# A change to a kernel

A Trainium2 kernel in raw Bass. Each change is traced through the code before it is run; then its result is given, and at the end why.

## The inputs

The reference program's inputs, by name, type and shape:

~~~text
x: float32 [4, 256, 256]
ctx_2048: float32 [4, 64, 256]
itok_BxS_0_1023: int32 [4, 256]
L0_xattn_ln_w: float32 [256]
L0_xattn_ln_b: float32 [256]
L0_xattn_wq: float32 [2048, 256]
L0_xattn_wq_scale: float32 []
L0_xattn_q_in_scale: float32 [256]
L0_xattn_wqx: float32 [2048, 256]
L0_xattn_wqx_scale: float32 []
L0_xattn_qx_in_scale: float32 [256]
L0_xattn_wk: float32 [1024, 256]
L0_xattn_wk_scale: float32 []
L0_xattn_k_in_scale: float32 [256]
L0_xattn_wv: float32 [1024, 256]
L0_xattn_wv_scale: float32 []
L0_xattn_v_in_scale: float32 [256]
L0_xattn_w_kv_x: float32 [2048, 256]
L0_xattn_qln_w: float32 [128]
L0_xattn_qln_b: float32 [128]
L0_xattn_kln_w: float32 [128]
L0_xattn_kln_b: float32 [128]
L0_xattn_qxln_w: float32 [128]
L0_xattn_qxln_b: float32 [128]
L0_xattn_kxln_w: float32 [128]
L0_xattn_kxln_b: float32 [128]
L0_xattn_wproj: float32 [256, 4096]
L0_xattn_proj_w_scale: float32 []
L0_xattn_proj_in_scale: float32 []
L0_xattn_proj_smooth: float32 [4096]
L0_ffn_gate_weight: float32 [32, 256]
L0_ffn_gate_up_proj: float32 [32, 192, 256]
L0_ffn_down_proj: float32 [32, 256, 96]
L0_ffn_similarity: float32 [32, 32]
L1_xattn_W_kvc: float32 [256, 64]
L1_xattn_W_dq: float32 [256, 96]
L1_xattn_W_uq: float32 [96, 2048]
L1_xattn_W_qr: float32 [96, 1024]
L1_xattn_W_uk: float32 [64, 2048]
L1_xattn_W_kr: float32 [64, 64]
L1_xattn_W_uv: float32 [64, 2048]
L1_xattn_W_o: float32 [2048, 256]
L1_ffn_wq_gate: int32 [704, 256]
L1_ffn_s_gate: float32 [704]
L1_ffn_wq_up: int32 [704, 256]
L1_ffn_s_up: float32 [704]
L1_ffn_wq_down: int32 [256, 704]
L1_ffn_s_down: float32 [256]
~~~

## The kernel

This version passes the check below. Parts that the changes do not touch are left out, as marked.

~~~python
from contextlib import ExitStack
import concourse.bass as bass
from concourse import mybir
import numpy as np
ALU = mybir.AluOpType
ACT = mybir.ActivationFunctionType
F32 = mybir.dt.float32
FR = mybir.dt.float32r
BF = mybir.dt.bfloat16
U16 = mybir.dt.uint16
U32 = mybir.dt.uint32
I32 = mybir.dt.int32
X = mybir.AxisListType.X
PE, AC, DV, PO, SP = "pe", "ac", "dv", "po", "sp"
EPS = 1e-5
NEG = 1e30
class Queues:
# ... lines 18 to 22 left out
    def fresh(self, name):
        self.made += 1
        return self.ctx.enter_context(self.nc.semaphore(f"{name}{self.made}"))
    def do(self, e, fns, waits=()):
        if e not in self.sem or self.n[e] >= self.LIMIT:
            self.sem[e], self.n[e] = self.fresh(f"s_{e}_"), 0
        self.n[e] += 1
        self.q[e].append(("run", tuple(w for w in waits if w), fns if isinstance(fns, list) else [fns], self.sem[e], 1))
        return (self.sem[e], self.n[e])
    def dma(self, e, pairs, waits=()):
        s = self.fresh("d_")
        for i, (o, a) in enumerate(pairs):
            self.q[e].append(("dma", tuple(w for w in waits if w) if i == 0 else (), (o, a), s, 16))
        return (s, 16 * len(pairs))
    def wait(self, e, waits):
        self.q[e].append(("wait", tuple(waits), None, None, 0))
    def play(self, e, eng):
        seen = {}
        for kind, waits, what, s, inc in self.q[e]:
            for ws, wv in waits:
                if seen.get(ws.name, 0) < wv:
                    eng.wait_ge(ws, wv)
# ... lines 45 to 49 left out
            elif kind == "dma":
                eng.dma_start(what[0], what[1]).then_inc(s, inc)
class Ring:
    def __init__(self, n):
        self.n, self.at, self.users = n, 0, [[] for _ in range(n)]
    def take(self):
        i = self.at % self.n
        self.at += 1
        w, self.users[i] = self.users[i], []
        return i, w
    def free(self, i, *tokens):
        self.users[i] += tokens
def program(nc, A, out, stages=4):
    ctx = ExitStack()
    Q = Queues(nc, ctx)
    do = Q.do
    def bcast(ap, shape):
        return ap.to_broadcast(shape) if hasattr(ap, "to_broadcast") else ap.broadcast_to(shape)
    with ctx:
        def sb(name, shape, dt, c=ctx):
            return c.enter_context(nc.sbuf_tensor(name, shape, dt))
        PS = ctx.enter_context(nc.psum_tensor("PS", [128, 8, 512], F32))
        banks = Ring(8)
        xt = sb("xt", [128, 8, 256], F32)
        idf = sb("idf", [128, 128], F32)
        ctxT = sb("ctxT", [128, 2, 256], F32)
        st = sb("st", [128, 8, 6], F32)
        mv = sb("mv", [128, 8, 2], F32)
        rs = sb("rs", [128, 8], F32)
        xn = sb("xn", [128, 8, 256], F32)
        t_x = Q.dma(SP, [(xt[:], A["x"].rearrange("(c p) d -> p c d", p=128))])
        t_id = Q.dma(AC, [(idf[:], A["idf"])])
        t_ctx = Q.dma(AC, [(ctxT[:], A["ctxT"].rearrange("(k p) t -> p k t", p=128))])
        ve = sb("ve", [128, 8], F32)
        nt = sb("nt", [128, 84], F32)
        def newton(y, v, n, t):
            t = do(DV, lambda e: e.tensor_tensor(n, y, y, ALU.mult), [t])
            t = do(DV, lambda e: e.tensor_tensor(n, n, v, ALU.mult), [t])
            t = do(DV, lambda e: e.tensor_scalar(n, n, -0.5, 1.5, ALU.mult, ALU.add), [t])
            return do(DV, lambda e: e.tensor_tensor(y, y, n, ALU.mult), [t])
        def layernorm(src, ready, dst, free=()):
# ... lines 91 to 95 left out
            t = do(DV, lambda e: e.tensor_scalar(ve[:, :], mv[:, :, 1], EPS, None, ALU.add), [t_mv])
            t = do(AC, lambda e: e.activation(rs[:, :], ve[:, :], ACT.Sqrt), [t])
            t = do(DV, lambda e: e.reciprocal(rs[:, :], rs[:, :]), [t])
            t = newton(rs[:, :], ve[:, :], nt[:, 0:8], t)
            return [do(DV, lambda e, c=c: e.tensor_scalar(dst[:, c, :], src[:, c, :], mv[:, c, 0:1], rs[:, c:c + 1],
                                                          ALU.subtract, ALU.mult), [t]) for c in range(8)]
        def turn(src, t_src, evac):
            for k in range(2):
                for h in range(2):
                    b, w = banks.take()
                    t = do(PE, [lambda e, b=b, c=c, k=k: e.transpose(PS[:, b, (c % 4) * 128:(c % 4 + 1) * 128],
                                                                    src[:, c, k * 128:(k + 1) * 128], idf[:, :])
                                for c in range(4 * h, 4 * h + 4)], [*w, *t_src[4 * h:4 * h + 4], t_id])
                    banks.free(b, evac(k, h, b, t))
        c0 = ExitStack()
        with c0:
            vec = sb("vec", [128, 12], F32, c0)
            ln8 = sb("ln8", [128, 8], F32, c0)
            smo = sb("smo", [128, 32], F32, c0)
# ... lines 115 to 120 stand in the diff
            t_h0 = layernorm(xt, t_x, xn)
            t_hn = layernorm(xn, t_h0[-1], xn)
            t_iv = do(DV, lambda e: e.reciprocal(ivec[:].rearrange("p a b -> p (a b)"), vec[:, 4:12]), [t_vec])
            t_is = do(DV, lambda e: e.reciprocal(ismo[:, :], smo[:, :]), [t_vec])
            t_sp = do(DV, lambda e: e.tensor_tensor(sproj[:], sca[:, 4:5], sca[:, 5:6], ALU.mult), [t_vec])
            t_l8 = [do(DV, lambda e, j=j: e.tensor_scalar(ln8[:, j:j + 2], ln8[:, j:j + 2], float(128 ** -0.5), None, ALU.mult),
                       [t_vec]) for j in (0, 4)]
            t_ln = []
            cq = ExitStack()
            lnT = sb("lnT", [128, 2, 1024], F32, cq)
            def ev_ln(k, h, b, t):
                t = do(AC, lambda e: e.activation(lnT[:, k, h * 512:(h + 1) * 512], PS[:, b, :], ACT.Identity,
                                                  bias=vec[:, 2 + k:3 + k], scale=vec[:, k:k + 1]), [t, t_vec])
                t_ln.append(t)
                return t
            turn(xn, t_hn, ev_ln)
            def quant(y, tmpF, tmpT, dst, t_y, free):
                t = do(DV, lambda e: e.tensor_scalar(y, y, 448.0, -448.0, ALU.min, ALU.max), [*t_y])
                t = do(DV, lambda e: e.tensor_scalar(tmpF.bitcast(U16), y.bitcast(U16), 0x7F80, 0x0040,
                                                     ALU.bitwise_and, ALU.bitwise_or), [t, *free])
                t = do(DV, lambda e: e.tensor_scalar(tmpF, tmpF, 1.5 * 2.0 ** -6, None, ALU.max), [t])
                t = do(DV, lambda e: e.scalar_tensor_tensor(tmpT, tmpF, float(2 ** 20), y, ALU.mult, ALU.add), [t])
                return do(DV, lambda e: e.scalar_tensor_tensor(dst, tmpF, -float(2 ** 20), tmpT, ALU.mult, ALU.add), [t])
            t_xq = []
            with cq:
                yb = sb("yb0", [128, 2048], BF, cq)
                fb = sb("fb0", [128, 2048], BF, cq)
                tb = sb("tb0", [128, 2048], F32, cq)
                rb = sb("rb0", [128, 2048], F32, cq)
                nivec = sb("nivec", [128, 4, 2], F32, cq)
                t_niv = do(DV, lambda e: e.tensor_scalar(nivec[:], ivec[:], -1.0, None, ALU.mult), [t_iv])
                t_prev = []
                for i in range(4):
                    ts = []
                    for k in range(2):
                        q_, s_ = tb[:, k * 1024:(k + 1) * 1024], vec[:, 4 + 2 * i + k:5 + 2 * i + k]
                        r_ = rb[:, k * 1024:(k + 1) * 1024]
                        t = do(DV, lambda e, i=i, k=k, q_=q_: e.tensor_scalar(
                            q_, lnT[:, k, :], ivec[:, i, k:k + 1], None, ALU.mult), [t_iv, *t_ln, *t_prev])
                        t = do(DV, lambda e, k=k, q_=q_, s_=s_, r_=r_: e.scalar_tensor_tensor(
                            r_, q_, s_, lnT[:, k, :], ALU.mult, ALU.subtract), [t, *t_prev])
                        ts.append(do(DV, lambda e, i=i, k=k, q_=q_, r_=r_: e.scalar_tensor_tensor(
                            yb[:, k * 1024:(k + 1) * 1024], r_, nivec[:, i, k:k + 1], q_, ALU.mult, ALU.add), [t, t_niv]))
# ... lines 164 to 423 stand in the diff
                i, w = smr.take()
                b, bw = banks.take()
# ... lines 426 to 502 stand in the diff
                tx = do(DV, lambda e, b=b: e.scalar_tensor_tensor(xv, PS[:, b, :], sproj[:, 0:1], xv, ALU.mult, ALU.add),
# ... lines 504 to 561 stand in the diff
        def split(src, hi, lo, ready, users, eh=AC, el=DV):
            if eh == AC:
                th = do(AC, lambda e: e.activation(hi, src, ACT.Copy), [*ready, *users])
            else:
                th = do(eh, lambda e: e.tensor_copy(hi, src), [*ready, *users])
            tl = do(el, lambda e: e.tensor_tensor(lo, src, hi.bitcast(F32), ALU.subtract), [*ready, th, *users])
            return [th, tl]
        def split_turn(t_src, hi, lo, toks):
            def ev(k, h, b, t):
                ts = split(PS[:, b, :], hi[:, k, h * 512:(h + 1) * 512], lo[:, k, h * 512:(h + 1) * 512], [t], [])
                toks.extend(ts)
                return ts[1]
            turn(xn, t_src, ev)
        def gated(c, xh, xl, tx, ntile, tile, gate, t_extra, name):
            r4 = Ring(4)
            sg = [sb(f"{name}sg{i}", [128, 512], F32, c) for i in range(2)]
            hf = [sb(f"{name}hf{i}", [128, 512], F32, c) for i in range(2)]
            hh = [sb(f"{name}hh{i}", [128, 512], FR, c) for i in range(2)]
            hl = [sb(f"{name}hl{i}", [128, 512], FR, c) for i in range(2)]
# ... lines 581 to 583 left out
            def down(last):
                j, h, i, t_h, W, tw, release = pend.pop(0)
                fns = []
# ... lines 587 to 597 left out
            for j in range(ntile):
                W, tw, rel = tile(j)
                for h in range(2):
                    cols = slice(h * 512, (h + 1) * 512)
                    bs = []
                    for gu in range(2):
                        b, w = r4.take()
                        fns = []
# ... lines 606 to 622 left out
        with c1:
            if stages > 1:
                fence([*end, (Q.sem[PO], Q.n[PO])] if Q.n.get(PO) else end)
# ... lines 626 to 704 left out
                t_wt = do(DV, lambda e: e.tensor_tensor(v8[:], v8[:], up(s8[:], 8), ALU.mult), [t, ti])
# ... lines 706 to 1032 left out
        Q.wait(SP, [t_out])
# ... lines 1034 to 1049 left out
def layout(v):
# ... lines 1051 to 1056 left out
    L = "L0_xattn_"
# ... lines 1058 to 1064 left out
    o["sca"] = f(np.tile(np.stack([g[L + n].reshape(()) for n in (
        "wq_scale", "wqx_scale", "wk_scale", "wv_scale", "proj_w_scale", "proj_in_scale")])[None], (128, 1)))
# ... lines 1067 to 1119 left out
    A = {n: nc.dram_tensor(f"in_{n}", a.shape, mybir.dt.from_np(a.dtype), kind="ExternalInput").ap()
         for n, a in arrays.items()}
# ... lines 1122 to 1125 left out
~~~

## The check

Each version is built for the chip and then run in the instruction-level simulator with its race detector on. The run must end, and the outputs must be finite and agree with the reference within bounds. A version can fail by a data race, a semaphore race, a deadlock, NaN or inf, wrong values, a read of memory that it has not written, or a refusal by the build. The simulator fills memory that was never written with NaN and refuses most reads of bytes that still belong to an earlier tile.

## Change 1, to the kernel above

~~~diff
--- before.py
+++ after.py
@@ -115,6 +115,10 @@
             sca = sb("sca", [128, 6], F32, c0)
             t_vec = Q.dma(AC, [(vec[:], A["vec"]), (ln8[:], A["ln8"]), (smo[:], A["smo"]), (sca[:], A["sca"])])
             xq = [sb(f"xq{i}", [128, 2, 1024], FR, c0) for i in range(4)]
+            WH = sb("WH", [128, 2, 1536], FR, c0)
+            WL = sb("WL", [128, 2, 1536], FR, c0)
+            PH = sb("PH", [128, 8, 256], FR, c0)
+            PL = sb("PL", [128, 8, 256], FR, c0)
             ivec = sb("ivec", [128, 4, 2], F32, c0)
             ismo = sb("ismo", [128, 32], F32, c0)
             sproj = sb("sproj", [128, 1], F32, c0)
@@ -164,260 +168,261 @@
                     t = quant(yb[:, :], fb[:, :], tb[:, :], xq[i][:].rearrange("p k t -> p (k t)"), ts, t_prev)
                     t_prev = [t]
                     t_xq.append(t)
-            wst = [sb(f"wst{i}", [128, 2, 256], F32, c0) for i in range(2)]
-            wring = Ring(2)
-            WH = sb("WH", [128, 2, 1536], FR, c0)
-            WL = sb("WL", [128, 2, 1536], FR, c0)
-            w_users = []
-            PH = sb("PH", [128, 8, 256], FR, c0)
-            PL = sb("PL", [128, 8, 256], FR, c0)
+            NWS = 3
+            wst = [sb(f"wst{i}", [128, 2, 256], F32, c0) for i in range(NWS)]
+            wring = Ring(NWS)
+            w_users = [[] for _ in range(6)]
             p_users = []
-            KV = sb("KV", [128, 2, 256], F32, c0)
-            kv_users = []
+            def pieces(src, hi, lo, users, scale=None):
+                i, w = wring.take()
+                t = Q.dma(SP, [(wst[i][:], src)], w)
+                if scale is not None:
+                    for k in range(2):
+                        ts = do(PO, lambda e, i=i, k=k: e.tensor_scalar(
+                            wst[i][:, k, :], wst[i][:, k, :], scale[:, k:k + 1], None, ALU.mult), [t, t_vec])
+                    t = ts
+                th = do(PO, lambda e, i=i: e.tensor_scalar(hi, wst[i][:], 1.0, None, ALU.mult), [t, *users])
+                tl = do(PO, lambda e, i=i: e.tensor_tensor(lo, wst[i][:], hi.bitcast(F32), ALU.subtract), [th, *users])
+                wring.free(i, tl)
+                return tl
             def load_w(gp):
                 toks = []
-                users = list(w_users)
-                w_users.clear()
                 for j in range(6):
-                    i, w = wring.take()
-                    s = (0, 0, 1, 1, 2, 3)[j]
-                    td = Q.dma(SP, [(wst[i][:], A["wall"][gp, :, :, j * 256:(j + 1) * 256])], w + t_xq[-1:])
-                    t = None
-                    for k in range(2):
-                        t = do(PO, lambda e, i=i, k=k, s=s: e.tensor_scalar(
-                            wst[i][:, k, :], wst[i][:, k, :], vec[:, 4 + 2 * s + k:5 + 2 * s + k], None, ALU.mult), [td, t_vec])
-                    th = do(PO, lambda e, i=i, j=j: e.tensor_copy(WH[:, :, j * 256:(j + 1) * 256], wst[i][:]), [t, *users])
-                    tl = do(PO, lambda e, i=i, j=j: e.tensor_tensor(
-                        WL[:, :, j * 256:(j + 1) * 256], wst[i][:], WH[:, :, j * 256:(j + 1) * 256].bitcast(F32),
-                        ALU.subtract), [th, *users])
-                    wring.free(i, tl)
-                    toks.append(tl)
+                    s, o = (0, 0, 1, 1, 2, 3)[j], slice(j * 256, (j + 1) * 256)
+                    toks.append(pieces(A["wall"][gp, :, :, o], WH[:, :, o], WL[:, :, o], w_users[j], vec[:, 4 + 2 * s:6 + 2 * s]))
+                    w_users[j] = []
                 return toks
             def load_p(gp):
-                toks = []
-                users = list(p_users)
+                toks = [pieces(A["wproj"][gp, :, 2 * j:2 * j + 2, :], PH[:, 2 * j:2 * j + 2, :], PL[:, 2 * j:2 * j + 2, :],
+                               list(p_users)) for j in range(4)]
                 p_users.clear()
-                for j in range(4):
-                    i, w = wring.take()
-                    td = Q.dma(SP, [(wst[i][:], A["wproj"][gp, :, 2 * j:2 * j + 2, :])], w + t_xq[-1:])
-                    th = do(PO, lambda e, i=i, j=j: e.tensor_copy(PH[:, 2 * j:2 * j + 2, :], wst[i][:]), [td, *users])
-                    tl = do(PO, lambda e, i=i, j=j: e.tensor_tensor(
-                        PL[:, 2 * j:2 * j + 2, :], wst[i][:], PH[:, 2 * j:2 * j + 2, :].bitcast(F32), ALU.subtract),
-                        [th, *users])
-                    wring.free(i, tl)
-                    toks.append(tl)
                 return toks
-            raw = sb("raw", [128, 8, 1280], F32, c0)
-            raws = Ring(8)
-            vr = sb("vr", [128, 10, 256], F32, c0)
-            vrs = Ring(10)
-            kraw = xn[:, 6:8, :]
+            raw = sb("raw", [128, 4, 1280], F32, c0)
+            raws = Ring(4)
+            vr = sb("vr", [128, 8, 256], F32, c0)
+            vrs = Ring(8)
+            kraw = sb("kraw", [128, 2, 256], F32, c0)
             vx = sb("vx", [64, 4, 256], F32, c0)
             st6 = sb("st6", [128, 24, 6], F32, c0)
-            mv2 = [sb(f"mv2{i}", [128, 84, 2], F32, c0) for i in range(2)]
-            rs2 = sb("rs2", [128, 84], F32, c0)
+            mvq = sb("mvq", [128, 2, 20, 2], F32, c0)
+            rsq = sb("rsq", [128, 2, 20], F32, c0)
+            ntq = sb("ntq", [128, 20], F32, c0)
+            mvk = sb("mvk", [128, 4, 2], F32, c0)
+            rsk = sb("rsk", [128, 4], F32, c0)
             qT = [sb(f"qT{i}", [128, 4, 256], F32, c0) for i in range(2)]
             qxT = [sb(f"qxT{i}", [128, 4, 256], F32, c0) for i in range(2)]
             kT = [sb(f"kT{i}", [128, 2, 256], F32, c0) for i in range(2)]
             kxT = sb("kxT", [128, 2, 256], F32, c0)
-            P = [sb(f"P{i}", [128, 4, 256], F32, c0) for i in range(2)]
-            PT = [sb(f"PT{i}", [128, 2, 512], F32, c0) for i in range(2)]
-            sm = [sb(f"sm{i}", [128, 3, 8], F32, c0) for i in range(2)]
-            smr, ptr = Ring(2), Ring(2)
+            NP_ = 5
+            P = [sb(f"P{i}", [128, 2, 256], F32, c0) for i in range(NP_)]
+            sm = [sb(f"sm{i}", [128, 3, 8], F32, c0) for i in range(NP_)]
+            smr = Ring(NP_)
+            NPT = 4
+            PT = [sb(f"PT{i}", [128, 2, 256], F32, c0) for i in range(NPT)]
+            ptr = Ring(NPT)
             yT = sb("yT", [128, 8, 256], BF, c0)
-            yr = Ring(1)
             yt = xn[:, 0:4, :].rearrange("p a b -> p (a b)")
             yF = xn[:, 4:6, :].rearrange("p a b -> p (a b)").bitcast(BF)
             cat = sb("cat", [128, 8, 256], FR, c0)
             state = {}
-            slot, vslot, t_raw, t_st = {}, {}, {}, {}
-            def P1(gp, c):
-                r, rw = raws.take()
-                slot[gp, c] = r
-                rv, vw = vrs.take()
-                vslot[gp, c] = rv
+            slot, vslot, t_st = {}, {}, {}
+            SEG = [[(0, 0, 512, 0)], [(1, 512, 512, 0)], [(2, 1024, 256, 0), (3, 1280, 256, 256)]]
+            def P1(gp, c, j):
+                if j == 0:
+                    slot[gp, c], state["rw", gp, c] = raws.take()
+                    vslot[gp, c], state["vw", gp, c] = vrs.take()
+                r, rv = slot[gp, c], vslot[gp, c]
+                rw, vw = state["rw", gp, c], state["vw", gp, c]
                 tw = state["w", gp]
                 tc = slice(c * 128, (c + 1) * 128)
-                segs = [[(0, 0, 512, 0)], [(1, 512, 512, 0)], [(2, 1024, 256, 0), (3, 1280, 256, 256)]]
-                toks = []
-                for seg in segs:
-                    b, w = banks.take()
-                    fns = []
-                    for s, w0, n, o in seg:
-                        for k in range(2):
-                            for i, W in enumerate((WH, WL)):
-                                fns.append(lambda e, s=s, k=k, W=W, w0=w0, n=n, o=o, b=b, i=i: e.matmul(
-                                    PS[:, b, o:o + n], xq[s][:, k, tc], W[:, k, w0:w0 + n],
-                                    start=(k == 0 and i == 0), stop=(k == 1 and i == 1)))
-                    t = do(PE, fns, [*w, *t_xq, *tw])
-                    ev = [do(AC, lambda e, s=s, w0=w0, n=n, o=o, b=b: e.activation(
-                        vr[:, rv, :] if s == 3 else raw[:, r, w0:w0 + n], PS[:, b, o:o + n], ACT.Copy,
-                        scale=sca[:, s:s + 1]), [t, *(vw if s == 3 else rw), t_vec])
-                        for s, w0, n, o in seg]
-                    banks.free(b, *ev)
-                    toks += ev
-                w_users.append(t)
-                t_raw[gp, c] = toks[3]
-                mvb = mv2[gp % 2]
-                for h in range(10):
-                    ts = do(DV, lambda e, h=h: e.bn_stats(st6[:, c % 2 * 10 + h, :], raw[:, r, h * 128:(h + 1) * 128]),
-                            [toks[-2], state.get(("st", c % 2))])
-                for h in range(10):
-                    ta = do(DV, lambda e, h=h: e.bn_aggr(mvb[:, c * 10 + h, :], st6[:, c % 2 * 10 + h, :]), [ts])
-                state["st", c % 2] = ta
-                t_st[gp, c] = ta
+                b, w = banks.take()
+                fns = []
+                for s, w0, n, o in SEG[j]:
+                    for k in range(2):
+                        for i, W in enumerate((WH, WL)):
+                            fns.append(lambda e, s=s, k=k, W=W, w0=w0, n=n, o=o, b=b, i=i: e.matmul(
+                                PS[:, b, o:o + n], xq[s][:, k, tc], W[:, k, w0:w0 + n],
+                                start=(k == 0 and i == 0), stop=(k == 1 and i == 1)))
+                t = do(PE, fns, [*w, *[t_xq[s] for s, _, _, _ in SEG[j]], tw[2 * j], tw[2 * j + 1]])
+                ev = [do(AC, lambda e, s=s, w0=w0, n=n, o=o, b=b: e.activation(
+                    vr[:, rv, :] if s == 3 else raw[:, r, w0:w0 + n], PS[:, b, o:o + n], ACT.Copy,
+                    scale=sca[:, s:s + 1]), [t, *(vw if s == 3 else rw), t_vec])
+                    for s, w0, n, o in SEG[j]]
+                banks.free(b, *ev)
+                w_users[2 * j] = [t]
+                w_users[2 * j + 1] = [t]
+                if j == 2:
+                    state["v", gp, c] = ev[1]
+                state["ev", gp, c, j] = ev[0]
+            def ST(gp, c, j):
+                r = slot[gp, c]
+                par = (gp * 4 + c // 2) % 2
+                o = c % 2 * 10
+                hs = (range(0, 4), range(4, 8), range(8, 10))[j]
+                for h in hs:
+                    ts = do(DV, lambda e, h=h: e.bn_stats(st6[:, o + h, :], raw[:, r, h * 128:(h + 1) * 128]),
+                            [state["ev", gp, c, j], state.get(("st", o, j))])
+                for h in hs:
+                    ta = do(DV, lambda e, h=h: e.bn_aggr(mvq[:, par, o + h, :], st6[:, o + h, :]),
+                            [ts, state.get(("nm", gp * 4 + c // 2 - 2))])
+                state["st", o, j] = ta
+                t_st[gp, c, j] = ta
+            def rsqrt(v, y, n, ready, eng):
+                t = do(DV, lambda e: e.tensor_scalar(v, v, EPS, None, ALU.add), ready)
+                t = do(DV, lambda e: e.tensor_scalar(y.bitcast(I32), v.bitcast(I32), 1, None, ALU.logical_shift_right), [t])
+                t = do(DV, lambda e: e.tensor_scalar(y.bitcast(I32), y.bitcast(I32), -1.0, float(0x5F3759DF), ALU.mult, ALU.add), [t])
+                for _ in range(3):
+                    t = do(eng, lambda e: e.tensor_tensor(n, y, y, ALU.mult), [t])
+                    t = do(eng, lambda e: e.tensor_tensor(n, n, v, ALU.mult), [t])
+                    t = do(eng, lambda e: e.tensor_scalar(n, n, -0.5, 1.5, ALU.mult, ALU.add), [t])
+                    t = do(eng, lambda e: e.tensor_tensor(y, y, n, ALU.mult), [t])
+                return t
+            def NM(s):
+                gp, bb = s // 4, s % 4
+                par = s % 2
+                ready = [t_st[gp, c, j] for c in (2 * bb, 2 * bb + 1) for j in range(3)]
+                t = rsqrt(mvq[:, par, :, 1], rsq[:, par, :], ntq[:, :], ready, PO)
+                for ci in range(2):
+                    for h in range(10):
+                        v = raw[:, slot[gp, 2 * bb + ci], h * 128:(h + 1) * 128]
+                        tn = do(PO, lambda e, v=v, ci=ci, h=h: e.tensor_scalar(
+                            v, v, mvq[:, par, ci * 10 + h, 0:1], rsq[:, par, ci * 10 + h:ci * 10 + h + 1],
+                            ALU.subtract, ALU.mult), [t])
+                        state["nmh", s, ci, h] = tn
+                state["nm", s] = tn
             def KX(gp):
-                td = Q.dma(SP, [(KV[:], A["wkvx"][gp, :, :, 0:256])], kv_users + t_xq[-1:])
+                i, w = wring.take()
+                td = Q.dma(SP, [(wst[i][:], A["wkvx"][gp, :, :, 0:256])], w)
                 b, w = banks.take()
                 t = do(PE, [lambda e, c=c, k=k, b=b: e.matmul(
-                    PS[:, b, c * 256:(c + 1) * 256], ctxT[:, k, c * 128:(c + 1) * 128], KV[:, k, :],
+                    PS[:, b, c * 256:(c + 1) * 256], ctxT[:, k, c * 128:(c + 1) * 128], wst[i][:, k, :],
                     start=(k == 0), stop=(k == 1)) for c in range(2) for k in range(2)], [*w, td, t_ctx])
-                kv_users[:] = [t]
-                tk = do(AC, lambda e, b=b: e.activation(kraw.rearrange("p a b -> p (a b)"), PS[:, b, :], ACT.Copy),
-                        [t, *state.get("kraw", t_xq[-1:])])
-                banks.free(b, tk)
-                mvb = mv2[gp % 2]
+                wring.free(i, t)
+                state["kx", gp] = do(AC, lambda e, b=b: e.activation(kraw[:].rearrange("p a b -> p (a b)"), PS[:, b, :], ACT.Copy),
+                                     [t, *state.get("kraw", [])])
+                banks.free(b, state["kx", gp])
+            def KS(gp):
                 for i in range(4):
-                    ts = do(DV, lambda e, i=i: e.bn_stats(st6[:, 20 + i, :], kraw[:, i // 2, (i % 2) * 128:(i % 2 + 1) * 128]), [tk, state.get("st2")])
+                    ts = do(DV, lambda e, i=i: e.bn_stats(st6[:, 20 + i, :], kraw[:, i // 2, (i % 2) * 128:(i % 2 + 1) * 128]),
+                            [state["kx", gp], state.get("st2")])
                 for i in range(4):
-                    ta = do(DV, lambda e, i=i: e.bn_aggr(mvb[:, 80 + i, :], st6[:, 20 + i, :]), [ts])
-                state["kxs", gp] = state["st2"] = ta
+                    ta = do(DV, lambda e, i=i: e.bn_aggr(mvk[:, i, :], st6[:, 20 + i, :]), [ts, state.get("kn")])
+                state["st2"] = ta
+                t = rsqrt(mvk[:, :, 1], rsk[:, :], ntq[:, 0:4], [ta], PO)
+                for i in range(4):
+                    v = kraw[:, i // 2, (i % 2) * 128:(i % 2 + 1) * 128]
+                    t2 = do(PO, lambda e, v=v, i=i: e.tensor_scalar(v, v, mvk[:, i, 0:1], rsk[:, i:i + 1],
+                                                                   ALU.subtract, ALU.mult), [t])
+                state["kn"] = t2
+            def KT(gp):
+                b, w = banks.take()
+                tp = do(PE, [lambda e, b=b, i=i: e.transpose(
+                    PS[:, b, (i % 2) * 256 + (i // 2) * 128:(i % 2) * 256 + (i // 2) * 128 + 128],
+                    kraw[:, i // 2, (i % 2) * 128:(i % 2 + 1) * 128], idf[:, :]) for i in range(4)], [*w, state["kn"], t_id])
+                state["kraw"] = [tp]
+                te = do(AC, lambda e, b=b: e.activation(kxT[:].rearrange("p a b -> p (a b)"), PS[:, b, :], ACT.Identity,
+                                                        scale=ln8[:, 6:7], bias=ln8[:, 7:8]),
+                        [tp, *state.get(("kxu", gp - 1), [])])
+                banks.free(b, te)
+                state["kxT", gp] = te
             def VX(gp):
-                td = Q.dma(SP, [(KV[:], A["wkvx"][gp, :, :, 256:512])], kv_users)
+                i, w = wring.take()
+                td = Q.dma(SP, [(wst[i][:], A["wkvx"][gp, :, :, 256:512])], w)
                 tv = []
                 for j in range(2):
                     b, w = banks.take()
-                    t = do(PE, [lambda e, i=i, k=k, b=b: e.matmul(
-                        PS[0:64, b, (i % 2) * 256:(i % 2 + 1) * 256], ctxT[:, k, i * 64:(i + 1) * 64], KV[:, k, :],
-                        start=(k == 0), stop=(k == 1)) for i in (2 * j, 2 * j + 1) for k in range(2)], [*w, td])
+                    t = do(PE, [lambda e, q=q, k=k, b=b: e.matmul(
+                        PS[0:64, b, (q % 2) * 256:(q % 2 + 1) * 256], ctxT[:, k, q * 64:(q + 1) * 64], wst[i][:, k, :],
+                        start=(k == 0), stop=(k == 1)) for q in (2 * j, 2 * j + 1) for k in range(2)], [*w, td])
                     tv.append(do(AC, lambda e, b=b, j=j: e.activation(
                         vx[:, 2 * j:2 * j + 2, :].rearrange("p a b -> p (a b)"), PS[0:64, b, :], ACT.Copy),
                         [t, *state.get(("vxu", gp - 1), [])]))
                     banks.free(b, tv[-1])
-                kv_users[:] = [t]
+                wring.free(i, t)
                 state["vx", gp] = tv
-            def SQ(gp):
-                m, r = mv2[gp % 2], rs2
-                v = m[:, :, 1]
-                t = do(DV, lambda e: e.tensor_scalar(v, v, EPS, None, ALU.add),
-                       [t_st[gp, 7], state["kxs", gp]])
-                t = do(AC, lambda e: e.activation(r[:, :], v, ACT.Sqrt), [t, state.get("rsu")])
-                t = do(DV, lambda e: e.reciprocal(r[:, :], r[:, :]), [t])
-                state["rs", gp] = newton(r[:, :], v, nt[:, :], t)
-            def KT(gp):
-                m, r, z = mv2[gp % 2], rs2, kxT
-                t = None
-                for i in range(4):
-                    v = kraw[:, i // 2, (i % 2) * 128:(i % 2 + 1) * 128]
-                    t = do(DV, lambda e, v=v, i=i: e.tensor_scalar(v, v, m[:, 80 + i, 0:1], r[:, 80 + i:81 + i],
-                                                                   ALU.subtract, ALU.mult), [state["rs", gp]])
+            def P2(s, j):
+                gp, bb = s // 4, s % 4
                 b, w = banks.take()
-                tp = do(PE, [lambda e, b=b, i=i: e.transpose(
-                    PS[:, b, (i % 2) * 256 + (i // 2) * 128:(i % 2) * 256 + (i // 2) * 128 + 128],
-                    kraw[:, i // 2, (i % 2) * 128:(i % 2 + 1) * 128], idf[:, :]) for i in range(4)], [*w, t, t_id])
-                state["kraw"] = [tp]
-                te = do(AC, lambda e, b=b: e.activation(z[:].rearrange("p a b -> p (a b)"), PS[:, b, :], ACT.Identity,
-                                                        scale=ln8[:, 6:7], bias=ln8[:, 7:8]),
-                        [tp, *state.get(("kxu", gp - 1), [])])
+                fns = []
+                for hh in range(2):
+                    for ci in range(2):
+                        fns.append(lambda e, b=b, hh=hh, ci=ci: e.transpose(
+                            PS[:, b, hh * 256 + ci * 128:hh * 256 + ci * 128 + 128],
+                            raw[:, slot[gp, 2 * bb + ci], (2 * j + hh) * 128:(2 * j + hh + 1) * 128], idf[:, :]))
+                tp = do(PE, fns, [*w, *[state["nmh", s, ci, 2 * j + 1] for ci in range(2)], t_id])
+                dst = (qT, qT, qxT, qxT, kT)[j][s % 2]
+                o = (0, 2, 0, 2, 0)[j]
+                v = (0, 0, 4, 4, 2)[j]
+                te = do(AC, lambda e, b=b: e.activation(
+                    dst[:, o:o + 2, :].rearrange("p a b -> p (a b)"), PS[:, b, :], ACT.Identity,
+                    scale=ln8[:, v:v + 1], bias=ln8[:, v + 1:v + 2]), [tp, *t_l8, *state.get(("qu", s - 2), [])])
                 banks.free(b, te)
-                state["kxT", gp] = te
-            def P2(s):
-                gp, bb = s // 4, s % 4
-                m, r = mv2[gp % 2], rs2
-                tn = []
-                for c in (2 * bb, 2 * bb + 1):
-                    for h in range(10):
-                        v = raw[:, slot[gp, c], h * 128:(h + 1) * 128]
-                        t = do(DV, lambda e, v=v, c=c, h=h: e.tensor_scalar(
-                            v, v, m[:, c * 10 + h, 0:1], r[:, c * 10 + h:c * 10 + h + 1], ALU.subtract, ALU.mult),
-                            [state["rs", gp]])
-                    tn.append(t)
-                state["rsu"] = t
-                te = []
-                for j in range(5):
-                    b, w = banks.take()
-                    fns = []
-                    for hh in range(2):
-                        for ci in range(2):
-                            fns.append(lambda e, b=b, hh=hh, ci=ci, j=j: e.transpose(
-                                PS[:, b, hh * 256 + ci * 128:hh * 256 + ci * 128 + 128],
-                                raw[:, slot[gp, 2 * bb + ci], (2 * j + hh) * 128:(2 * j + hh + 1) * 128], idf[:, :]))
-                    tp = do(PE, fns, [*w, *tn])
-                    dst = (qT, qT, qxT, qxT, kT)[j][s % 2]
-                    o = (0, 2, 0, 2, 0)[j]
-                    v = (0, 0, 4, 4, 2)[j]
-                    te.append(do(AC, lambda e, b=b, dst=dst, o=o, v=v: e.activation(
-                        dst[:, o:o + 2, :].rearrange("p a b -> p (a b)"), PS[:, b, :], ACT.Identity,
-                        scale=ln8[:, v:v + 1], bias=ln8[:, v + 1:v + 2]), [tp, *t_l8, *state.get(("qu", s - 2), [])]))
-                    banks.free(b, te[-1])
-                for c in (2 * bb, 2 * bb + 1):
-                    raws.free(slot[gp, c], tp)
-                state["qT", s] = te
-            def a_self(u):
-                s, g = u
-                gp, bb = s // 4, s % 4
+                state["qT", s, j] = te
+                if j == P2ORDER[-1]:
+                    for c in (2 * bb, 2 * bb + 1):
+                        raws.free(slot[gp, c], tp)
+            P2ORDER = (4, 0, 1, 2, 3)
+            def scores(u):
+                s, h = u
+                g = h // 2
                 q_, k_ = qT[s % 2], kT[s % 2]
                 i, w = smr.take()
-                te = []
-                for h in range(2):
-                    b, bw = banks.take()
-                    t = do(PE, [lambda e, b=b, h=h, c=c: e.matmul(
-                        PS[:, b, c * 256:(c + 1) * 256], q_[:, 2 * g + h, c * 128:(c + 1) * 128], k_[:, g, :],
-                        start=True, stop=True) for c in range(2)], [*bw, *state["qT", s]])
-                    tm = do(DV, lambda e, b=b, h=h: e.tensor_reduce(
-                        sm[i][:, 0, 2 * h:2 * h + 2], PS[:, b, :].rearrange("p (c t) -> p c t", c=2), X, ALU.max,
-                        negate=True), [t, *w])
-                    for c in range(2):
-                        x_ = do(AC, lambda e, b=b, h=h, c=c: e.activation(
-                            P[i][:, 2 * h + c, :], PS[:, b, c * 256:(c + 1) * 256], ACT.Exp,
-                            bias=sm[i][:, 0, 2 * h + c:2 * h + c + 1], accum_out=sm[i][:, 1, 2 * h + c:2 * h + c + 1]), [tm, *w])
-                    te.append(x_)
-                    banks.free(b, x_)
+                b, bw = banks.take()
+                t = do(PE, [lambda e, b=b, c=c: e.matmul(
+                    PS[:, b, c * 256:(c + 1) * 256], q_[:, h, c * 128:(c + 1) * 128], k_[:, g, :],
+                    start=True, stop=True) for c in range(2)], [*bw, state["qT", s, h // 2], state["qT", s, 4]])
+                tm = do(DV, lambda e, b=b: e.tensor_reduce(
+                    sm[i][:, 0, 0:2], PS[:, b, :].rearrange("p (c t) -> p c t", c=2), X, ALU.max, negate=True), [t, *w])
+                for c in range(2):
+                    tx = do(AC, lambda e, b=b, c=c: e.activation(
+                        P[i][:, c, :], PS[:, b, c * 256:(c + 1) * 256], ACT.Exp,
+                        bias=sm[i][:, 0, c:c + 1], accum_out=sm[i][:, 1, c:c + 1]), [tm, *w])
+                banks.free(b, tx)
                 state.setdefault(("qu", s), []).append(t)
-                tr = do(DV, lambda e: e.reciprocal(sm[i][:, 2, 0:4], sm[i][:, 1, 0:4]), te)
-                for j in range(4):
-                    tn = do(DV, lambda e, j=j: e.tensor_scalar(P[i][:, j, :], P[i][:, j, :], sm[i][:, 2, j:j + 1], None,
+                return i, tx
+            def norm(u, st_):
+                i, tx = st_
+                tr = do(DV, lambda e: e.reciprocal(sm[i][:, 2, 0:2], sm[i][:, 1, 0:2]), [tx])
+                for j in range(2):
+                    tn = do(PO, lambda e, j=j: e.tensor_scalar(P[i][:, j, :], P[i][:, j, :], sm[i][:, 2, j:j + 1], None,
                                                                ALU.mult), [tr])
                 return i, tn
-            def b_self(u, st_):
+            def turn_p(u, st_):
+                s, h = u
                 i, tn = st_
                 z, zw = ptr.take()
-                te = []
-                for tc in range(2):
-                    b, bw = banks.take()
-                    t = do(PE, [lambda e, b=b, j=j, tc=tc: e.transpose(
-                        PS[:, b, j * 128:(j + 1) * 128], P[i][:, j, tc * 128:(tc + 1) * 128], idf[:, :])
-                        for j in range(4)], [*bw, tn])
-                    if tc:
-                        x_ = do(AC, lambda e, b=b: e.activation(PT[z][:, 1, :], PS[:, b, :], ACT.Copy), [t, *zw])
-                    else:
-                        x_ = do(DV, lambda e, b=b: e.tensor_copy(PT[z][:, 0, :], PS[:, b, :]), [t, *zw])
-                    te.append(x_)
-                    banks.free(b, x_)
+                b, bw = banks.take()
+                t = do(PE, [lambda e, b=b, c=c, tc=tc: e.transpose(
+                    PS[:, b, tc * 256 + c * 128:tc * 256 + c * 128 + 128], P[i][:, c, tc * 128:(tc + 1) * 128], idf[:, :])
+                    for tc in range(2) for c in range(2)], [*bw, tn])
+                dst = PT[z][:].rearrange("p a b -> p (a b)")
+                if h in PTDV:
+                    te = do(DV, lambda e, b=b: e.tensor_copy(dst, PS[:, b, :]), [t, *zw])
+                else:
+                    te = do(AC, lambda e, b=b: e.activation(dst, PS[:, b, :], ACT.Copy), [t, *zw])
+                banks.free(b, te)
                 smr.free(i, t)
                 return z, te
-            def c_self(u, st_):
-                s, g = u
+            def times_v(u, st_):
+                s, h = u
                 gp, bb = s // 4, s % 4
+                g = h // 2
                 z, te = st_
-                y, yw = state["y", s]
                 b, bw = banks.take()
                 t = do(PE, [lambda e, b=b, tc=tc: e.matmul(
-                    PS[:, b, :], vr[:, vslot[gp, 2 * bb + tc], g * 128:(g + 1) * 128], PT[z][:, tc, :],
+                    PS[:, b, 0:256], vr[:, vslot[gp, 2 * bb + tc], g * 128:(g + 1) * 128], PT[z][:, tc, :],
                     start=(tc == 0), stop=(tc == 1)) for tc in range(2)],
-                    [*bw, *te, t_raw[gp, 2 * bb], t_raw[gp, 2 * bb + 1]])
+                    [*bw, te, state["v", gp, 2 * bb], state["v", gp, 2 * bb + 1]])
                 ptr.free(z, t)
-                for h in range(2):
-                    k = 8 * gp + 2 * g + h
-                    x_ = do(AC, lambda e, b=b, h=h, k=k: e.activation(
-                        yT[:, 2 * g + h, :], PS[:, b, h * 256:(h + 1) * 256], ACT.Copy, scale=ismo[:, k:k + 1]),
-                        [t, t_is, *yw])
-                banks.free(b, x_)
-                state.setdefault(("yt", s), []).append(x_)
-                if g == 1:
+                k = 8 * gp + h
+                ty = do(AC, lambda e, b=b: e.activation(
+                    yT[:, h, :], PS[:, b, 0:256], ACT.Copy, scale=ismo[:, k:k + 1]), [t, t_is, state.get(("q8", s - 1, 0))])
+                banks.free(b, ty)
+                state["yt", s, 0] = ty
+                if h == 3:
                     for c in (2 * bb, 2 * bb + 1):
                         vrs.free(vslot[gp, c], t)
-            def a_cross(u):
+            def x_scores(u):
                 s, _ = u
                 gp, bb = s // 4, s % 4
                 q_ = qxT[s % 2]
@@ -426,77 +431,75 @@
                 t = do(PE, [lambda e, b=b, h=h, c=c: e.matmul(
                     PS[:, b, (2 * h + c) * 64:(2 * h + c + 1) * 64], q_[:, h, c * 128:(c + 1) * 128],
                     kxT[:, h // 2, bb * 64:(bb + 1) * 64], start=True, stop=True)
-                    for h in range(4) for c in range(2)], [*bw, *state["qT", s], state["kxT", gp]])
+                    for h in range(4) for c in range(2)], [*bw, state["qT", s, 2], state["qT", s, 3], state["kxT", gp]])
                 state.setdefault(("qu", s), []).append(t)
                 state.setdefault(("kxu", gp), []).append(t)
-                pf = P[i][:].rearrange("p a b -> p (a b)")[:, 0:512]
+                pf = P[i][:].rearrange("p a b -> p (a b)")
                 p3 = pf.rearrange("p (j t) -> p j t", t=64)
                 ps3 = PS[:, b, :].rearrange("p (j t) -> p j t", t=64)
                 tm = do(DV, lambda e: e.tensor_reduce(sm[i][:, 0, :], ps3, X, ALU.max), [t, *w])
                 ts = do(DV, lambda e: e.tensor_tensor(p3, ps3, sm[i][:, 0, :].unsqueeze(2).to_broadcast([128, 8, 64]),
                                                       ALU.subtract), [tm, *w])
                 banks.free(b, ts)
-                tx = do(AC, lambda e: e.activation(pf, pf, ACT.Exp), [ts])
+                return i, do(AC, lambda e: e.activation(pf, pf, ACT.Exp), [ts])
+            def x_norm(u, st_):
+                i, tx = st_
+                p3 = P[i][:].rearrange("p a b -> p (a b)").rearrange("p (j t) -> p j t", t=64)
                 tm = do(DV, lambda e: e.tensor_reduce(sm[i][:, 1, :], p3, X, ALU.add), [tx])
                 tr = do(DV, lambda e: e.reciprocal(sm[i][:, 2, :], sm[i][:, 1, :]), [tm])
-                tn = do(DV, lambda e: e.tensor_tensor(p3, p3, sm[i][:, 2, :].unsqueeze(2).to_broadcast([128, 8, 64]),
-                                                      ALU.mult), [tr])
-                return i, tn
-            def b_cross(u, st_):
+                return i, do(DV, lambda e: e.tensor_tensor(
+                    p3, p3, sm[i][:, 2, :].unsqueeze(2).to_broadcast([128, 8, 64]), ALU.mult), [tr])
+            def x_turn(u, st_):
                 i, tn = st_
-                z, zw = ptr.take()
-                te = []
+                zs = []
                 for g in range(2):
+                    z, zw = ptr.take()
                     b, bw = banks.take()
                     t = do(PE, [lambda e, b=b, j=j, g=g: e.transpose(
-                        PS[0:64, b, j * 128:(j + 1) * 128], P[i][:].rearrange("p a b -> p (a b)")[:, (4 * g + j) * 64:(4 * g + j + 1) * 64],
+                        PS[0:64, b, j * 128:(j + 1) * 128],
+                        P[i][:].rearrange("p a b -> p (a b)")[:, (4 * g + j) * 64:(4 * g + j + 1) * 64],
                         idf[:, :]) for j in range(4)], [*bw, tn])
-                    if g:
-                        x_ = do(AC, lambda e, b=b: e.activation(PT[z][0:64, 1, :], PS[0:64, b, :], ACT.Copy), [t, *zw])
+                    dst = PT[z][0:64].rearrange("p a b -> p (a b)")
+                    if 4 + g in PTDV:
+                        te = do(DV, lambda e, b=b, dst=dst: e.tensor_copy(dst, PS[0:64, b, :]), [t, *zw])
                     else:
-                        x_ = do(DV, lambda e, b=b: e.tensor_copy(PT[z][0:64, 0, :], PS[0:64, b, :]), [t, *zw])
-                    te.append(x_)
-                    banks.free(b, x_)
+                        te = do(AC, lambda e, b=b, dst=dst: e.activation(dst, PS[0:64, b, :], ACT.Copy), [t, *zw])
+                    zs.append((z, te))
+                    banks.free(b, te)
                 smr.free(i, t)
-                return z, te
-            def c_cross(u, st_):
+                return zs
+            def x_times_v(u, zs):
                 s, _ = u
                 gp, bb = s // 4, s % 4
-                z, te = st_
-                y, yw = state["y", s]
-                for g in range(2):
+                for g, (z, te) in enumerate(zs):
                     b, bw = banks.take()
-                    t = do(PE, lambda e, b=b, g=g: e.matmul(
-                        PS[:, b, :], vx[:, bb, g * 128:(g + 1) * 128], PT[z][0:64, g, :], start=True, stop=True),
-                        [*bw, *te, *state["vx", gp]])
+                    t = do(PE, lambda e, b=b, g=g, z=z: e.matmul(
+                        PS[:, b, :], vx[:, bb, g * 128:(g + 1) * 128], PT[z][0:64].rearrange("p a b -> p (a b)"),
+                        start=True, stop=True), [*bw, te, *state["vx", gp]])
+                    ptr.free(z, t)
                     for h in range(2):
                         k = 8 * gp + 4 + 2 * g + h
-                        x_ = do(AC, lambda e, b=b, h=h, k=k, g=g: e.activation(
+                        ty = do(AC, lambda e, b=b, h=h, k=k, g=g: e.activation(
                             yT[:, 4 + 2 * g + h, :], PS[:, b, h * 256:(h + 1) * 256], ACT.Copy, scale=ismo[:, k:k + 1]),
-                            [t, t_is, *yw])
-                    banks.free(b, x_)
-                ptr.free(z, t)
+                            [t, t_is, state.get(("q8", s - 1, 1))])
+                    banks.free(b, ty)
                 state.setdefault(("vxu", gp), []).append(t)
-                state.setdefault(("yt", s), []).append(x_)
-            def QO(s):
-                y, _ = state["y", s]
-                ts = []
-                for a in range(2):
-                    t = quant(yT[:, 4 * a:4 * a + 4, :].rearrange("p a b -> p (a b)"), yF, yt,
-                              cat[:, 4 * a:4 * a + 4, :].rearrange("p a b -> p (a b)"), state["yt", s],
-                              state.get("catu", []) + state.get("yF", t_xq[-1:]))
-                    state["yF"] = [t]
-                    ts.append(t)
-                yr.free(y, t)
-                state["cat", s] = t
+                state["yt", s, 1] = ty
+            PTDV = ()
+            def QO(s, a):
+                state["q8", s, a] = state["yF"] = quant(
+                    yT[:, 4 * a:4 * a + 4, :].rearrange("p a b -> p (a b)"), yF, yt,
+                    cat[:, 4 * a:4 * a + 4, :].rearrange("p a b -> p (a b)"), [state["yt", s, a]],
+                    [state.get("catu"), state.get("yF")])
             def OP(s):
                 gp, bb = s // 4, s % 4
                 b, w = banks.take()
                 t = do(PE, [lambda e, b=b, c=c, j=j, W=W: e.matmul(
                     PS[:, b, c * 256:(c + 1) * 256], cat[:, j, c * 128:(c + 1) * 128], W[:, j, :],
                     start=(j == 0 and W is PH), stop=(j == 7 and W is PL))
-                    for c in range(2) for j in range(8) for W in (PH, PL)], [*w, state["cat", s], *state["p", gp]])
-                state["catu"] = [t]
+                    for c in range(2) for j in range(8) for W in (PH, PL)],
+                    [*w, state["q8", s, 0], state["q8", s, 1], *state["p", gp]])
+                state["catu"] = t
                 if bb == 3:
                     p_users.append(t)
                 xv = xt[:, 2 * bb:2 * bb + 2, :].rearrange("p a b -> p (a b)")
@@ -504,58 +507,87 @@
                         [t, t_sp, t_h0[-1]] + state.get(("x", bb), []))
                 banks.free(b, tx)
                 state["x", bb] = [tx]
+            STEPS = 16
             state["w", 0] = load_w(0)
-            state["p", 0] = load_p(0)
             KX(0)
             VX(0)
-            for c in range(8):
-                P1(0, c)
-            SQ(0)
+            state["p", 0] = load_p(0)
+            KS(0)
             KT(0)
-            P2(0)
-            state["w", 1] = load_w(1)
-            pend_a, pend_b = [], []
-            def flow(kind, u):
-                if pend_b:
-                    k_, u_, st_ = pend_b.pop(0)
-                    (c_self if k_ == "s" else c_cross)(u_, st_)
-                if pend_a:
-                    k_, u_, st_ = pend_a.pop(0)
-                    pend_b.append((k_, u_, (b_self if k_ == "s" else b_cross)(u_, st_)))
-                if kind:
-                    pend_a.append((kind, u, (a_self if kind == "s" else a_cross)(u)))
-            for s in range(16):
-                gp, bb = s // 4, s % 4
-                flow("s", (s, 0))
-                if gp < 3:
-                    if bb == 0:
-                        KX(gp + 1)
-                    P1(gp + 1, 2 * bb)
-                flow("s", (s, 1))
-                if bb == 0 and s:
-                    VX(gp)
+            for j in range(3):
+                for c in range(4):
+                    P1(0, c, j)
+                    ST(0, c, j)
+                    if j == 2 and c == 1:
+                        NM(0)
+            NM(1)
+            for j in P2ORDER:
+                P2(0, j)
+            line = []
+            def flow(u):
+                for n in range(len(line) - 1, -1, -1):
+                    u_, k, st_ = line[n]
+                    x = u_[1] == 4
+                    if k == 2:
+                        (x_times_v if x else times_v)(u_, st_)
+                        line.pop(n)
+                    elif k == 1:
+                        line[n] = (u_, 2, (x_turn if x else turn_p)(u_, st_))
+                    else:
+                        line[n] = (u_, 1, (x_norm if x else norm)(u_, st_))
+                if u:
+                    line.insert(0, (u, 0, (x_scores if u[1] == 4 else scores)(u)))
+            def filler(s, k):
+                gp = s // 4
+                if s + 2 < STEPS:
+                    g2, b2 = (s + 2) // 4, (s + 2) % 4
+                    c2_ = (2 * b2, 2 * b2 + 1)
+                    if k == 0:
+                        P1(g2, c2_[0], 0)
+                        P1(g2, c2_[0], 1)
+                    elif k == 1:
+                        P1(g2, c2_[0], 2)
+                        ST(g2, c2_[0], 0)
+                        P1(g2, c2_[1], 0)
+                    elif k == 2:
+                        ST(g2, c2_[0], 1)
+                        ST(g2, c2_[0], 2)
+                        P1(g2, c2_[1], 1)
+                        P1(g2, c2_[1], 2)
+                    elif k == 3:
+                        ST(g2, c2_[1], 0)
+                        ST(g2, c2_[1], 1)
+                        ST(g2, c2_[1], 2)
+                        if b2 == 3 and g2 < 3:
+                            state["w", g2 + 1] = load_w(g2 + 1)
+                        NM(s + 2)
+                if s + 1 < STEPS and k < 5:
+                    P2(s + 1, P2ORDER[k])
+                if s % 4 == 0 and 0 < s < STEPS:
+                    if k == 0:
+                        KX(gp)
+                    elif k == 1:
+                        KS(gp)
+                    elif k == 3:
+                        KT(gp)
+                        VX(gp)
                 if s:
-                    QO(s - 1)
-                if gp < 3:
-                    P1(gp + 1, 2 * bb + 1)
-                if bb == 3 and gp < 3:
-                    if gp < 2:
-                        state["w", gp + 2] = load_w(gp + 2)
-                    SQ(gp + 1)
-                state["y", s] = yr.take()
-                flow("c", (s, 0))
-                if bb == 3 and gp < 3:
-                    KT(gp + 1)
-                if s < 15:
-                    P2(s + 1)
-                if s:
-                    OP(s - 1)
-                if bb == 0 and gp:
-                    state["p", gp] = load_p(gp)
-            flow(None, None)
-            flow(None, None)
-            QO(15)
-            OP(15)
+                    if k == 2:
+                        QO(s - 1, 0)
+                    elif k == 3:
+                        QO(s - 1, 1)
+                    elif k == 4:
+                        OP(s - 1)
+                        if s % 4 == 0 and s < STEPS:
+                            state["p", gp] = load_p(gp)
+            for s in range(STEPS):
+                for k in range(5):
+                    flow((s, k))
+                    filler(s, k)
+            for k in range(5):
+                flow(None)
+                if k >= 2:
+                    filler(STEPS, k)
         def fence(tokens):
             for e in (PE, AC, DV, PO, SP):
                 Q.wait(e, tokens)
~~~

### Trace

1. The hunks in order.
   - WH, WL, PH, PL move up, ahead of `cq`.
   - After `cq`: `wst` becomes three slots, `KV` goes, and `w_users` becomes six lists. `pieces` replaces the load loops, and its DMA waits are `w` only.
   - `raw` shrinks to 4 slots and `vr` to 8. `kraw` leaves `xn` and becomes its own tensor. `mvq`, `rsq`, `ntq`, `mvk`, `rsk` are new. P has 5 slots of 2 KiB and PT has 4.
   - P1 is split by segment and waits on `t_xq[s]` for its segment. ST, NM, KS and an integer-seeded `rsqrt` on DV/PO are new.
   - KX and VX use `wst`. P2 is per j. Attention is four stages deep. QO is per half.
   - OP waits on both `q8` tokens, and the driver loop is new.

2. Space, bytes per partition. The outer tensors come to about 19.1 KiB. The early c0 set is xq 32, WH and WL 24, PH and PL 16, and small ones, about 72.4 KiB. The late c0 set is wst 6, raw 20, vr 8, kraw 2, vx 4, qT 8, qxT 8, kT 4, kxT 2, P 10, PT 8, yT 4, cat 8, about 1.7 small, so near 94 KiB. The sum is about 185 KiB, well below the roughly 208 KiB usable. The early set with the 32 KiB of `cq` is smaller. Space closes.

3. Ring depth and program order. Unit (s,3) is scored at flow (s,3), normalised at (s,4), turned at (s+1,0), and multiplied by V at (s+1,1). `QO(s, 0)` is issued at filler (s+1,2), after `state["yt", s, 0]` exists. Unit (s,4) reaches `x_times_v` at (s+1,2), and `QO(s, 1)` follows at (s+1,3). `times_v` for (s+1,0) comes at flow (s+1,3) and reads `("q8", s, 0)`, already set. P holds at most three live units of 5, and PT has 4 slots. For s = 15 the flush runs `x_times_v` at k = 2, then fillers (16,2), (16,3), (16,4) do both QO halves and OP. No name is missing.

4. Raw and V slots. `P1(g2, c, 0)` for s+2 takes the raw pair of s. Those are freed in P2(s) at its last j (3), issued in filler (s-1,4). The V pair of s-2 is freed at flow (s-1,1). The waits `rw` and `vw` therefore hold real tokens. KT and VX at (s,3) find `kxu` and `vxu` of gp-1 complete, since the last cross unit ended at (s,2). No cycle shows.

5. New operands. The Pool instructions in `pieces`, `rsqrt`, NM and `norm` touch only SBUF. The shift and the seed run on DV through 4-byte views; the seed's fp32 rounding is absorbed by three Newton steps. `mvq` is rewritten only after `("nm", s-2)`, so the statistics are guarded.

6. Does the first quantisation of yT race with the transposes that read `xn`? `state.get("yF")` is None at first, where the old code used `t_xq[-1:]`. The writes to `yF` are on DV behind `yt`, which follows P1's matmuls on `t_xq`, which follow `t_ln`, which follow the transposes. That chain closes it.

7. Does the first load into `wst` wait for the owner of its bytes? The tensors of `cq` are lnT 8 KiB, yb 4, fb 4, tb 8, rb 8, nivec, and the `with cq:` block ends before `wst = [sb(f"wst{i}", ..., c0) ...]`. The block exit deallocates them, so the next allocations take their addresses. Counted from the start of lnT: wst0 0 to 2 KiB, wst1 2 to 4, wst2 4 to 6, all inside lnT (0 to 8). The exact offset assumes stack placement; the removed code agrees that the bytes are shared, since every first load carried `w + t_xq[-1:]`.

8. The waits of the new load. `i, w = wring.take()` gives `w = []` for the first three takes, then `t = Q.dma(SP, [(wst[i][:], src)], w)`. The printed SP queue before it holds only the load of `xt`, also without waits. The three weight DMAs issue immediately. Meanwhile `ev_ln` on AC writes `lnT[:, k, ...]`, and DV reads lnT in every `i` of the quantisation. Neither side waits for the other: the AC writes wait on PE and `t_vec`, and PO waits on the DMA and `t_vec` only. PO's scale, in place on wst0, and its subtraction into WL also read bytes that AC writes. Nothing orders these.

9. Does moving WH and WL ahead of `cq` cure this? It protects only PO's outputs; the staging slots stay in the released area. The later takes wait on `tl` of PO, which itself has no edge to `t_xq`, so they do not help either.

10. A second place: P1 waits on `t_xq[s] for s, _, _, _ in SEG[j]`, so j = 0 waits on `t_xq[0]` alone. raw covers about 6 to 26 KiB, which overlaps the end of lnT, yb, fb, tb and the start of rb. After `t_xq[0]`, DV still quantises i = 1, 2, 3 through yb, fb, tb, rb while AC evacuates into `raw[:, r, w0:w0 + n]`. The old P1 waited on all of `t_xq`. The new wait leaves AC's write unordered with DV's later reads and writes.

11. Another aliased write: KX(0) writes `kraw` from AC with waits `[t, *state.get("kraw", [])]`, where t needs only the DMA and `t_ctx`. kraw lies at about 34 KiB under the stack count, past the end of `cq`'s bulk, so this one may miss. vr at 26 to 34 KiB covers rb, and its segment waits on `t_xq[2]` and `t_xq[3]`, which closes it.

12. Weighing. The build should accept the kernel, and no deadlock shows. The unguarded weight DMAs into the released lnT bytes are unordered on every schedule, beginning with the first load. Damaged weights or activations could also give wrong values, but the race detector should meet the DMA against the AC or DV accesses first. The forecast is a data race.

Verdict before the run: it fails with a data race (chance of passing: 4 in 100).

### Result

The version failed with a data race.

~~~text
RaceCondition: Single-core race (core 0)
WRITE(lnT) without proper synchronization with prior op READ(wst0) which is Pool instruction #9, but this WRITE is only synchronized with Pool instructions through #4.
Prior Instruction I-10192 :  PL TensorTensor wait:S[s_po_9]>=3 out=[dt.float32r@WL_set:[[3072, 128], [1536, 2], [1, 256]]] in=[dt.float32@wst0_set:[[512, 128], [1, 512]], dt.float32@WH_set:[[3072, 128], [1536, 2], [1, 256]]] op=AluOpType.subtract  update:S[s_po_9]++1
Current Instruction I-374 : ACT Activation wait:S[d_4]>=64 out=[dt.float32@lnT_set:[[2048, 128], [1, 512]]] in=[dt.float32@PS_set:[[4096, 128], [1, 512]], dt.float32@vec_set+2:[[12, 128], [1, 1]], dt.float32@vec_set:[[12, 128], [1, 1]], 0] func=ActivationFunctionType.Identity  update:S[s_ac_6]++1
~~~

## Trying a fix

Steps 7 and 8 found it: Activation I-374 writes `lnT`, synchronised through Pool #4, while Pool #9, I-10192, reads `wst0`. The repair must give early-written tensors bytes apart from `cq`, keeping the prefetch. That includes step 10's `raw`, and `kraw`, `vx`, `kxT` and the statistics, which would otherwise slide under `cq`.

~~~diff
--- before.py
+++ after.py
@@ -120,4 +120,16 @@
             PH = sb("PH", [128, 8, 256], FR, c0)
             PL = sb("PL", [128, 8, 256], FR, c0)
+            NWS = 3
+            wst = [sb(f"wst{i}", [128, 2, 256], F32, c0) for i in range(NWS)]
+            raw = sb("raw", [128, 4, 1280], F32, c0)
+            kraw = sb("kraw", [128, 2, 256], F32, c0)
+            vx = sb("vx", [64, 4, 256], F32, c0)
+            st6 = sb("st6", [128, 24, 6], F32, c0)
+            mvq = sb("mvq", [128, 2, 20, 2], F32, c0)
+            rsq = sb("rsq", [128, 2, 20], F32, c0)
+            ntq = sb("ntq", [128, 20], F32, c0)
+            mvk = sb("mvk", [128, 4, 2], F32, c0)
+            rsk = sb("rsk", [128, 4], F32, c0)
+            kxT = sb("kxT", [128, 2, 256], F32, c0)
             ivec = sb("ivec", [128, 4, 2], F32, c0)
             ismo = sb("ismo", [128, 32], F32, c0)
@@ -169,6 +181,4 @@
                     t_prev = [t]
                     t_xq.append(t)
-            NWS = 3
-            wst = [sb(f"wst{i}", [128, 2, 256], F32, c0) for i in range(NWS)]
             wring = Ring(NWS)
             w_users = [[] for _ in range(6)]
@@ -198,20 +208,10 @@
                 p_users.clear()
                 return toks
-            raw = sb("raw", [128, 4, 1280], F32, c0)
             raws = Ring(4)
             vr = sb("vr", [128, 8, 256], F32, c0)
             vrs = Ring(8)
-            kraw = sb("kraw", [128, 2, 256], F32, c0)
-            vx = sb("vx", [64, 4, 256], F32, c0)
-            st6 = sb("st6", [128, 24, 6], F32, c0)
-            mvq = sb("mvq", [128, 2, 20, 2], F32, c0)
-            rsq = sb("rsq", [128, 2, 20], F32, c0)
-            ntq = sb("ntq", [128, 20], F32, c0)
-            mvk = sb("mvk", [128, 4, 2], F32, c0)
-            rsk = sb("rsk", [128, 4], F32, c0)
             qT = [sb(f"qT{i}", [128, 4, 256], F32, c0) for i in range(2)]
             qxT = [sb(f"qxT{i}", [128, 4, 256], F32, c0) for i in range(2)]
             kT = [sb(f"kT{i}", [128, 2, 256], F32, c0) for i in range(2)]
-            kxT = sb("kxT", [128, 2, 256], F32, c0)
             NP_ = 5
             P = [sb(f"P{i}", [128, 2, 256], F32, c0) for i in range(NP_)]
~~~

The moved tensors take about 35 KiB ahead of `cq`, so the early peak is near 159 KiB and the late total stays near 185 KiB. What remains over the released bytes starts with `vr`, whose segment waits on `t_xq[3]`; `qT`, `qxT`, `kT` and `P` follow `NM(0)`, which needs that segment's statistics. The first fault may have hidden another, in the integer seed, the Pool work or the deeper pipeline, so passing is likely but not certain. Chance of passing: 77 in 100.

The patched version passed the check.

The pass bears out the forecast: the patch cures the fault by placement, with no wait added, and keeps the early loads and the per-segment waits of P1. It gives up the reuse of `cq`'s bytes by `wst` and `raw`, 26 KiB; the early peak grows by about 35 KiB. Contrary to the text of the fix, `raw` and `kxT` did not have to move: their first writes already follow the last quantisation, through `KS(0)` and `KT(0)`. The patched version was not run on a chip. No run tested the moves of `raw`, `kraw`, `vx`, `kxT` or the statistics alone. No further place to mend shows in the printed code.

## Why change 1 failed

The deciding rule, from the code and the message, is that bytes passed to a new tensor need an ordering edge from the old one's accesses to the new one's first write. Before the change `w + t_xq[-1:]` supplied it: every load into the staging slots waited for the last quantisation.

A chip is exposed too: the overview of the Trainium skill states that engines synchronise only through semaphores. The second and third `load_p` pieces wait on the KX and VX matmuls queued behind the transposes on PE, so their DMAs can land in lnT while DV reads it. Harm is likely; not run.

The trace in hindsight. The verdict was right. Steps 7 and 8 decided it, and step 8 names the reported access: PO's "subtraction into WL also read bytes that AC writes". Step 12 is false in one phrase, "should meet the DMA against the AC or DV accesses first": the reported pair is a Pool read and an ACT write. Step 9 is false where it says that the later takes wait on `tl` of PO: the second and third `load_p` takes wait on the matmuls of KX and VX, which have no edge to `t_xq` either, so its conclusion stands. The message agrees with the overlap that step 7 left to stack placement. Step 10 is right about the overlap and the narrowed wait, but false where it calls AC's write unordered. `KS(0)` and `KT(0)` are issued before the first P1. The DV work of `KS(0)` stands behind all four quantisations in DV's queue, and `state["kn"]` follows that work. The transposes of `KT(0)` on PE wait on `state["kn"]`, and P1's matmuls stand behind them in PE's queue. So the first write of `raw` follows the last quantisation.

To carry over. When a change drops a wait from the first write of a buffer allocated after a released scope, list the released tensors whose bytes it takes and find the edge from their last accesses to that write. Do the same where a wait on all producers is narrowed to one; the edge may run through other engines' queues, as it does for `raw` here.
